# A change to a kernel

A Trainium2 kernel in raw Bass. Each change is traced through the code before it is run; then its result is given, and at the end why.

## The inputs

From the reference program:

~~~python
kernel_name = 'mk_conv_attn_hybrid_d2_conv_nchw128_r2_04ec46'
~~~

The reference program's inputs, by name, type and shape:

~~~text
x: float32 [8, 64, 32, 32]
L0_conv_offset_w: float32 [18, 64, 3, 3]
L0_conv_offset_b: float32 [18]
L0_conv_weight: float32 [64, 64, 3, 3]
L0_conv_bias: float32 [64]
L1_attn_w_q: float32 [1024, 64]
L1_attn_w_k: float32 [1024, 64]
L1_attn_w_v: float32 [1024, 64]
L1_attn_w_o: float32 [64, 1024]
L1_ffn_sigma: float32 [16]
L1_ffn_phi: float32 [2048, 16]
L1_ffn_M_u: float32 [4, 3, 64, 64]
L1_ffn_M_phi_plus: float32 [4, 16, 64, 64]
L1_ffn_M_phi_minus: float32 [4, 16, 64, 64]
L1_ffn_log_weights: float32 [4]
L1_ffn_gumbel: float32 [4]
~~~

## The kernel

This version passes the check below. Parts that the changes do not touch are left out, as marked.

~~~python
from contextlib import ExitStack
import numpy as np
import concourse.bass as bass
from concourse import mybir
F32 = mybir.dt.float32
BF16 = mybir.dt.bfloat16
F32R = mybir.dt.float32r
I32 = mybir.dt.int32
ALU = mybir.AluOpType
ACT = mybir.ActivationFunctionType
AX = mybir.AxisListType
P = 128
B, C, H, W = 8, 64, 32, 32
S = H * W
G = B // 2
# ... lines 16 to 18 left out
PIX = HP * HP
NCH = -(-PIX // P)
FRONT = HP + 1
HEADS, E = 16, 64
NPAIR = HEADS // 2
KF = 16
# ... lines 25 to 30 stand in the diff
class Names:
    pass
class Chain:
    def __init__(self, eng, sem, base=0):
        self.eng, self.sem, self.base, self.n = eng, sem, base, 0
    def __call__(self, ins):
        self.n += 1
        ins.then_inc(self.sem, 1)
        self.eng.wait_ge(self.sem, self.base + self.n)
def wait_apart(eng, sem, value, apart):
    eng.wait_ge(sem, value)
    eng.sem_inc(apart, 1)
def open_memory(nc, ctx, stage):
    def sb(name, shape, dt=F32):
        return ctx.enter_context(nc.sbuf_tensor(f"{stage}_{name}", shape, dt))
    def ps(name, shape, dt=F32):
        return ctx.enter_context(nc.psum_tensor(f"{stage}_{name}", shape, dt))
    def sem(name):
        return ctx.enter_context(nc.semaphore(f"{stage}_{name}"))
    return sb, ps, sem
def offsets_stage(nc, m, d):
    with ExitStack() as ctx:
        sb, ps, sem = open_memory(nc, ctx, "offsets")
# ... lines 54 to 81 left out
        s_w = sem("w")
        s_zero = sem("zero")
        s_dve = sem("dve")
# ... lines 85 to 87 left out
        s_sq = sem("sq")
# ... lines 89 to 99 left out
        with nc.Block() as block:
            @block.vector
            def _(dve):
                dve.memset(xpad[:, :, :], 0.0).then_inc(s_zero, 1)
                dve.memset(offw[:, :, :], 0.0).then_inc(s_zero, 1)
                dve.memset(zrow[:, :], 0.0).then_inc(s_zero, 1)
                dve.memset(m.IDX[:, B * NT:TILES, :], 0).then_inc(s_zero, 1)
                dve.memset(m.Wc[:, B * NT:TILES, :, :], 0.0).then_inc(s_zero, 1)
                dve.sem_inc(s_pixps, 3)
                dve.sem_inc(s_loop, 1)
                dve.sem_inc(s_offread, 1)
                dve.sem_inc(s_offS, 1)
                dve.sem_inc(s_pixT, 3)
        with nc.Block() as block:
            @block.sync
            def _(sp):
                for g in range(G):
                    sp.dma_start(m.X[:, g, :], d.x[2 * g:2 * g + 2].rearrange("b c h w -> (b c) (h w)")).then_inc(s_x, 16)
                sp.dma_start(pair_avg[:, :], d.pair_avg).then_inc(s_const, 16)
                for h in range(2):
                    sp.dma_start(offw[64 * h:64 * h + 64, :, 18 * h:18 * h + 18], d.offw).then_inc(s_w, 16)
                    sp.dma_start(offb[18 * h:18 * h + 18, :], d.offb).then_inc(s_w, 16)
# ... lines 122 to 124 left out
                sp.wait_ge(s_zero, 3)
                for corner in range(4):
                    shift = HP * (corner // 2) + corner % 2
                    for n, first in ((FRONT - shift, 0), (shift, FRONT - shift + B * PIX)):
                        if n:
                            sp.dma_start(d.table[first:first + n, corner, :], zrow[0:n, :]).then_inc(s_ends, 16)
                sp.wait_ge(s_ends, 6 * 16)
                with sp.Fori(0, G) as g:
                    sp.wait_ge(s_pixT, 3 * g + 3 + 3)
                    for corner in range(4):
                        shift = HP * (corner // 2) + corner % 2
                        rows = d.table[FRONT - shift:FRONT - shift + B * PIX].rearrange(
# ... lines 137 to 148 left out
            def _(dve):
                do = Chain(dve, s_dve)
# ... lines 151 to 172 left out
                N = 11
# ... lines 174 to 206 left out
                do = Chain(dve, s_dve, G * N + do.n)
# ... lines 208 to 215 left out
            def _(pe):
                pe.wait_ge(s_const, 64)
                pe.wait_ge(s_w, 64)
                pe.wait_ge(s_mv, 1)
                pe.matmul(psA[:, 0:G], pair_avg[:, :], dev[:, :], start=True, stop=True).then_inc(s_avg, 1)
                pe.wait_ge(s_sq, 1)
                pe.matmul(psA[:, G:2 * G], pair_avg[:, :], var[:, :], start=True, stop=True).then_inc(s_avg, 1)
# ... lines 223 to 247 left out
            def _(act):
                act.wait_ge(s_sq, 2)
                act.activation(dev[:, :], var[:, :], ACT.Sqrt).then_inc(s_std, 1)
                act.wait_ge(s_w, 64)
                with act.Fori(0, G) as g:
                    act.wait_ge(s_conv, g + 1)
                    act.wait_ge(s_offread, g + 1)
                    act.activation(offS[:, :].rearrange("p (a n) -> p a n", a=2), psO[0:36, :, :], ACT.Identity,
                                   bias=offb[:, :]).then_inc(s_offS, 1)
                    for k, w, n in ((0, 4, P), (1, 4, P), (2, 1, P), (2, 1, PIX - (NCH - 1) * P)):
                        if n == P:
                            act.wait_ge(s_pixps, 3 * g + k + 4)
                        if k == 0:
                            act.wait_ge(s_loop, g + 1)
                        first = 4 * k if n == P else NCH - 1
                        ins = act.activation(pixT[0:n, first:first + w, :].rearrange("p a b -> p (a b)"),
                                             psP[0:n, k, (first % 4) * P:(first % 4 + w) * P], ACT.Copy)
                        if k < 2 or n < P:
                            ins.then_inc(s_pixT, 1)
def deform_stage(nc, m, d):
    with ExitStack() as ctx:
        sb, ps, sem = open_memory(nc, ctx, "deform")
# ... lines 270 to 284 left out
        xT = sb("xT", [P, 2, P], F32R)
        xt = sb("xt", [P, 2, C])
# ... lines 287 to 292 stand in the diff
        s_xnT = sem("xnT")
        s_xh = sem("xh")
# ... lines 295 to 301 left out
        s_w = sem("w")
# ... lines 303 to 306 left out
        s_dve = sem("dve")
        s_apart = sem("apart")
        s_smp = sem("smp")
        s_smpT = sem("smpT")
        s_evac = sem("evac")
# ... lines 312 to 317 stand in the diff
                dve.memset(smpT[:, :, 4, :], 1.0).then_inc(s_ones, 1)
                dve.memset(m.T[:, 0, :, :], 0.0).then_inc(s_ones, 1)
                dve.memset(xt[:, :, 0:1], 1.0).then_inc(s_ones, 1)
                dve.sem_inc(s_st, 16)
                dve.sem_inc(s_xtst, 16)
                dve.sem_inc(s_gfree[0], 1)
                dve.sem_inc(s_gfree[1], 1)
                dve.sem_inc(s_smpT, 2)
                dve.sem_inc(s_evac, 2)
                dve.sem_inc(s_res, 2)
                dve.sem_inc(s_out, 2)
        with nc.Block() as block:
            @block.sync
            def _(sp):
                sp.dma_start(convw[:, 0:4, :], d.convw[0:512].rearrange("(k p) o -> p k o", p=P)).then_inc(s_w, 16)
                sp.dma_start(convw[0:64, 4, :], d.convw[512:576]).then_inc(s_w, 16)
                sp.dma_start(convw[64:65, 4, :], d.convb).then_inc(s_w, 16)
                sp.wait_ge(s_w, 48)
                for image, t0, n in ((0, 0, NT), (1, NT, FIRST - NT)):
                    sp.dma_start(xs[:, t0:t0 + n, :].rearrange("c t n -> c (t n)"),
# ... lines 338 to 343 stand in the diff
                for it in range(FIRST // 2):
                    image, t = divmod(2 * it, NT)
                    sp.wait_ge(s_xT, it + 1)
                    sp.dma_start(d.xn[image, :, t * P:(t + 2) * P],
# ... lines 348 to 353 stand in the diff
                sp.wait_ge(s_xs, 32)
            @block.gpsimd
            def _(pool):
                for it in range(FIRST // 2):
                    for r in range(2):
                        pool.wait_ge(s_gfree[r], it + 1)
                        pool.tensor_copy(idx[:, r, :], m.IDX[:, 2 * it + r, :]).then_inc(s_idx, 1)
                        pool.wait_ge(s_idx, 2 * it + r + 1)
                        for k in range(K2):
                            pool.indirect_dma_start(
                                gat[:, r, k, :, :].rearrange("p q c -> p (q c)"), None,
                                d.table.rearrange("r q c -> r (q c)"),
                                bass.IndirectOffsetOnAxis(idx[:, r, k:k + 1], 0)).then_inc(s_gath[r], 16)
            @block.vector
            def _(dve):
                dve.wait_ge(s_pw, 32)
# ... lines 370 to 375 stand in the diff
                        for r in range(2):
                            step = Chain(dve, s_dve, it * N + 2 * r)
# ... lines 378 to 380 left out
                            step(dve.tensor_tensor(v, v, w, ALU.mult))
                            step(dve.tensor_tensor(half[:, :, :, :].rearrange("p k q c -> p k (q c)"),
                                                   gat[:, r, :, 0:2, :].rearrange("p k q c -> p k (q c)"),
                                                   gat[:, r, :, 2:4, :].rearrange("p k q c -> p k (q c)"), ALU.add))
                            dve.sem_inc(s_gfree[r], 1)
# ... lines 386 to 391 stand in the diff
                            ins = dve.bn_stats(stats[:, r, :], m.T[:, t_of[r][0], t_of[r][1], :])
                        step(ins)
                        dve.sem_inc(s_apart, 1)
# ... lines 395 to 398 left out
                        dve.sem_inc(s_var, 1)
                        dve.wait_ge(s_std, it + 1)
                        step(dve.reciprocal(rstd[:, :], std[:, :]))
                        for r in range(2):
                            ins = dve.tensor_scalar(xn[:, r, :], m.T[:, t_of[r][0], t_of[r][1], :], mv[:, r, 0:1], rstd[:, r:r + 1],
                                                    ALU.subtract, ALU.mult)
                        ins.then_inc(s_xn, 1)
                        dve.wait_ge(s_xn, it + 1)
                        dve.wait_ge(s_xtst, 16 * it + 16)
                        dve.tensor_copy(xt[:, :, 1:C], xn[:, :, 1:C]).then_inc(s_xtl, 1)
# ... lines 409 to 414 stand in the diff
                pe.wait_ge(s_xs, 32)
                for it in range(FIRST // 2):
# ... lines 417 to 437 left out
            def _(act):
                for it in range(FIRST // 2):
                        for r in range(2):
                            n = it * 2 + r
                            act.wait_ge(s_smpT, n + 3)
                            act.wait_ge(s_res, n + 1)
                            act.activation(smpT[:, r, 0:4, :].rearrange("p k n -> p (k n)"), psT[:, r, 0, :], ACT.Copy)
                            act.activation(smpT[0:C, r, 4, :], psT[0:C, r, 1, 0:P], ACT.Copy).then_inc(s_evac, 1)
                        for r in range(2):
                            n = it * 2 + r
                            act.wait_ge(s_res, n + 3)
                            act.activation(m.T[:, 1 + n // NT, n % NT, :], psR[:, r, 0:C], ACT.Copy).then_inc(s_out, 1)
                        act.wait_ge(s_var, it + 1)
                        act.activation(std[:, :], var[:, :], ACT.Sqrt).then_inc(s_std, 1)
# ... lines 452 to 457 stand in the diff
K_AT, Q_AT = (0, 3), (1, 2)
# ... lines 459 to 476 left out
    i, k0, _ = MAX_OF[name][-1]
# ... lines 478 to 505 left out
    return sum((u[0] in BY_ACT) == by_act for _, _, u in units[:n])
# ... lines 507 to 509 left out
def columns(step):
# ... lines 511 to 517 left out
    first = S - P * tiles[0]
# ... lines 519 to 521 left out
def halves(step):
    cols = [(t, P * t, S) for t in STEPS[step]]
    if len(cols) == 1 and cols[0][0] < 4:
        t, c0, _ = cols[0]
        width = (S - c0) // 2
        first = HB if t == 3 else S - width
# ... lines 528 to 530 left out
        (t, c0, _), (t2, c2, _) = sorted(cols)
# ... lines 532 to 541 left out
OPENING = {}
for step in range(NS):
    for number, (part, _, first_col, _) in enumerate(halves(step)):
# ... lines 545 to 552 left out
def attention_stage(nc, m, d):
# ... lines 554 to 561 left out
    with ExitStack() as ctx:
        sb, ps, sem = open_memory(nc, ctx, "attention")
# ... lines 564 to 608 left out
        s_zero = sem("zero")
# ... lines 610 to 614 left out
        s_dve = sem("dve")
# ... lines 616 to 620 left out
        s_sum = sem("sum")
# ... lines 622 to 633 left out
        s_T = sem("T")
# ... lines 635 to 637 left out
            def _(sp):
                sp.dma_start(wv[:, :, :], d.wv).then_inc(s_wv, 16)
                sp.dma_start(wod[:, :, :], d.wo).then_inc(s_wv, 16)
                sp.dma_start(cosT[:, :], d.cos).then_inc(s_const, 16)
                sp.dma_start(sinT[:, :], d.sin).then_inc(s_const, 16)
                sp.dma_start(mask_f[:, :, :], d.masks).then_inc(s_const, 16)
                sp.wait_ge(s_wv, 32)
                sp.wait_ge(s_const, 48)
            @block.tensor
            def _(pe):
                pe.wait_ge(s_diff, 3)
                for h in range(HEADS):
                    ins = pe.matmul(pss[:, 0, C * h:C * h + C], wvd[:, h, :], wod[:, h, :], start=True, stop=True)
                ins.then_inc(s_wvo, 1)
            @block.scalar
            def _(act):
                act.wait_ge(s_init, 3)
                act.wait_ge(s_wvo, 1)
                act.activation(wo[:, :, 0:E], pss[:, 0, :].rearrange("p (h e) -> p h e", h=HEADS), ACT.Copy).then_inc(s_wvo, 1)
            @block.gpsimd
            def _(pool):
                pool.memset(wo[:, :, :], 0.0).then_inc(s_init, 1)
                pool.wait_ge(s_init, 1)
                for half in range(2):
                    pool.memset(wo[C * half:C * half + 1, :, E:E + 1], 1.0).then_inc(s_init, 1)
                    pool.wait_ge(s_init, 2 + half)
                pool.memset(probs[:, :], 1.0).then_inc(s_ones, 1)
# ... lines 665 to 690 left out
        with nc.Block() as block:
            @block.sync
            def _(sp):
# ... lines 694 to 697 left out
                def copy(pp, r, done):
# ... lines 699 to 701 left out
                    for n in range(2):
                        rows, others = slice(E * n, E * n + E), slice(E * (1 - n), E * (1 - n) + E)
# ... lines 704 to 707 left out
                    for n in range(2):
                        rows, others = slice(E * n, E * n + E), slice(E * (1 - n), E * (1 - n) + E)
# ... lines 710 to 774 left out
            def _(pe):
                def unit(h, u, slot, it, head=None):
# ... lines 777 to 794 left out
                    elif kind == "max":
                        if u in FIRST_USE:
                            pe.wait_ge(s_H, 8 * it + (4 * (k + 1) + FIRST_USE[u] + 3))
                        first = 0
                        for i, k0, nk in MAX_OF[u[1]]:
                            q, kt = (i % 4) * P, (k0 % 4) * P
                            width = max(nk * P, 2 * P)
                            for n in range(2):
                                rows = slice(E * n, E * n + E)
# ... lines 804 to 807 left out
                            if k0 + nk == i + 1:
                                for a in range(2):
                                    for n in range(2):
                                        rows = slice(E * n, E * n + E)
# ... lines 812 to 850 left out
                def pv(it, h, j, b=None):
# ... lines 852 to 857 left out
                    for n, (half, kt_, c0, c1) in enumerate(halves(j)):
                        q = poff[kt_] - P * kt_
                        first = (j, n) == OPENING[half, c0 // HB]
# ... lines 861 to 901 left out
            def _(act):
# ... lines 903 to 906 left out
                def unit(h, u, slot, n, it):
                    if u[0] == "S":
# ... lines 909 to 913 left out
                        act.activation(probs[:, pstep[j]:pstep[j] + width], pss[:, slot, lead:lead + width], ACT.Exp,
                                       scale=float(E) ** -0.5).then_inc(s_act, 1)
# ... lines 916 to 946 left out
            def _(dve):
# ... lines 948 to 954 left out
                def unit(h, u, slot, n, R, seen, before=None):
                    if u[0] not in BY_ACT:
                        dve.wait_ge(s_full, n + 1)
                    if u[0] == "max":
                        first = 0
# ... lines 960 to 978 left out
                def deform(op, it, k):
# ... lines 980 to 986 left out
                    elif op == "a":
# ... lines 988 to 991 left out
                        dve.tensor_tensor(smp[:, :].rearrange("p (k c) -> p k c", k=K2), v[:, :, 0:C], v[:, :, C:2 * C],
                                          ALU.add).then_inc(s_def, 1)
                    else:
# ... lines 995 to 999 left out
                        dve.sem_inc(s_apart, 1)
# ... lines 1001 to 1012 left out
                def spread(slot, n, it, k):
# ... lines 1014 to 1016 left out
                    dve.tensor_tensor(xT[C:P, k, :], pss[0:C, slot, 0:P], xT[0:C, k, :].bitcast(F32),
                                      ALU.subtract).then_inc(s_dve, 1)
# ... lines 1019 to 1035 left out
            def _(pool):
                def add(r, read, pair):
                    if not isinstance(pair, int) or 4 * pair + r > 1:
                        wait_apart(pool, s_low, 4 * pair + (r - 1), s_apart)
                    pool.wait_ge(s_dve, read)
                    pool.tensor_tensor(qk[:, r % 2, :], tA[:, r % 2, :], tB[:, r % 2, :], ALU.add).then_inc(s_sum, 1)
                def lower(r, pair):
                    if not isinstance(pair, int) or pair:
                        wait_apart(pool, s_ql if ROPE_OF[r][0] else s_dup, (64 if ROPE_OF[r][0] else KQ_COPIES) * pair, s_apart)
                    wait_apart(pool, s_sum, 4 * pair + r + 3, s_apart)
                    pool.wait_ge(s_H, 4 * pair + r + 3)
                    pool.tensor_tensor(nat_l[:, r, :], qk[:, r % 2, :], nat_h[:, r, :].bitcast(F32),
                                       ALU.subtract).then_inc(s_low, 1)
                def add_out(read, buffer, image, before):
                    wait_apart(pool, s_T, before + 2, s_apart)
                    wait_apart(pool, s_dve, read, s_apart)
                    t = m.T[:, image, :, :].rearrange("p t c -> p (t c)")
                    pool.tensor_tensor(t, t, scaled[:, buffer, :, :].rearrange("p t c -> p (t c)"),
                                       ALU.add).then_inc(s_T, 1)
# ... lines 1055 to 1088 left out
                                    add_out(it * DVE_BODY + (DVE_AHEAD + reads_before(ORDER, outs[h], False) + 1), h % 2,
                                            b + (c + CB - 1) // CB if h == 0 else b + 1, BODY_HEADS * it + h)
# ... lines 1091 to 1105 stand in the diff
        std = sb("std", [P, NT, 2])
        rstd = sb("rstd", [P, NT, 2])
        un = sb("un", [P, NT, 2, C])
        s_ln = sem("ln")
# ... lines 1110 to 1126 stand in the diff
                for b in range(2):
                    ins = dve.bn_stats(stats[:, t, b, :], m.T[:, 2 * g + (1 + b), t, :])
            step(ins)
            dve.sem_inc(s_apart, 1)
            for t in range(NT):
                for b in range(2):
                    ins = dve.bn_aggr(mv[:, t, b, :], stats[:, t, b, :])
            step(ins)
            step(dve.tensor_scalar(var[:, :, :], mv[:, :, :, 1], LN_EPS, None, ALU.add))
            dve.sem_inc(s_var, 1)
            dve.wait_ge(s_std, count + 1)
            step(dve.reciprocal(rstd[:, :, :], std[:, :, :]))
            for t in range(NT):
                for b in range(2):
                    ins = dve.tensor_scalar(un[:, t, b, :], m.T[:, 2 * g + (1 + b), t, :], mv[:, t, b, 0:1],
                                            rstd[:, t, b:b + 1], ALU.subtract, ALU.mult)
            ins.then_inc(s_un, 1)
# ... lines 1144 to 1262 stand in the diff
        up = sb("up", [P, 2, 2, 4, P], F32R)
        tz = sb("tz", [P, 2, 2, 2, P + HB + 1], F32R)
# ... lines 1265 to 1269 left out
        s_perm = sem("perm")
        s_traw = sem("traw")
        s_uTps = sem("uTps")
        s_uT = sem("uT")
# ... lines 1274 to 1279 left out
        s_mix = sem("mix")
# ... lines 1281 to 1284 left out
        def segment(c, rows=slice(0, P)):
            lo, hi, _ = SEGMENTS[c]
            return acc[rows, 4 * lo:4 * hi].rearrange("p (a n) -> p a n", a=4)
        with nc.Block() as block:
# ... lines 1289 to 1298 stand in the diff
                dve.sem_inc(s_fin, 1)
                dve.sem_inc(s_out, 16)
        with nc.Block() as block:
            @block.sync
            def _(sp):
                with sp.Fori(0, G) as g:
                    for k in range(KF):
                        sp.wait_ge(s_full, 64 * g + 4 * k + 4)
                        for part in range(2):
                            for odd in range(2):
                                at = ((part * KF + k) * 2 + odd) * PHI + (0 if odd else 1)
                                n = P + HB + odd
                                sp.dma_start(tz[:, k % 2, part, odd, 0:n].bitcast(F32),
                                             bass.AP(d.phis.tensor, at, [[1, P], [1, n]])).then_inc(s_tz[k % 2], 16)
                    sp.wait_ge(s_fin, g + 2)
                    sp.dma_start(d.out.rearrange("(g b) c h w -> g c b (h w)", b=2)[g],
                                 fin[:, :, :, :].rearrange("c b n a -> c b (n a)")).then_inc(s_out, 16)
# ... lines 1316 to 1328 stand in the diff
                        for e in range(4):
                            odd, p = e // 2, e % 2
                            pe.wait_ge(s_lo, 64 * g + 4 * k + e + 1)
                            src = p if not odd else 1 - p
                            off = P + (1 if odd and p == 1 else 0)
                            for n, (x, y) in enumerate(((0, 0), (0, 1), (1, 0))):
                                for a in range(4):
                                    first = min(P * a, HB - 2 * P)
                                    lag = off + first - P * a
                                    ins = pe.matmul(psE[:, e, first:HB], up[:, x, src, a, :],
                                                    tz[:, k % 2, y, odd, lag:lag + HB - first],
                                                    start=(n == 0 and a == 0), stop=(n == 2 and a == 3))
# ... lines 1341 to 1346 stand in the diff
                                    ins = pe.matmul(segment(c)[:, 2 * p.start:2 * p.stop, :],
                                                    mix[:, k, scales, odd, :, :].rearrange("p a c -> p (a c)"),
                                                    eo[:, k % 2, odd, p, :, lo:hi].rearrange("q a b n -> q (a b) n"),
                                                    start=False, stop=(k == KF - 1 and odd == 1), skip_group_check=True)
                        ins.then_inc(s_mix, 1)
# ... lines 1352 to 1384 left out
                    for k in range(KF):
                        conv(k)
                        if k:
                            mix_in(k - 1)
# ... lines 1389 to 1394 stand in the diff
                    act.wait_ge(s_upps, g + 1)
                    act.activation(up[:, 0, :, :, :].rearrange("p a b n -> p (a b n)"),
                                   psE[:, 2:4, :].rearrange("p a n -> p (a n)"), ACT.Copy).then_inc(s_up, 1)
                    for k in range(KF):
                        act.wait_ge(s_mix, KF * g + k + 1)
                        for e in range(4):
                            act.wait_ge(s_full, 64 * g + 4 * k + e + 9)
                            for b in range(2):
                                rows = slice(C * b, C * b + C)
                                ins = act.activation(eo[rows, k % 2, e // 2, e % 2, b, :], psE[rows, e, :], ACT.Copy,
                                                     scale=sig[rows, k:k + 1])
                            ins.then_inc(s_hi, 1)
                        if k == LN_AT:
                            std_of(act, g + 2)
                    act.wait_ge(s_mix, KF * g + KF + 2)
# ... lines 1410 to 1415 stand in the diff
                                      psE[:, 2:4, :].rearrange("p a n -> p (a n)"),
                                      up[:, 0, :, :, :].rearrange("p a b n -> p (a b n)").bitcast(F32),
                                      ALU.subtract).then_inc(s_upl, 1)
                    for k in range(KF):
                        for e in range(4):
                            dve.wait_ge(s_hi, 64 * g + 4 * k + e + 1)
                            for b in range(2):
                                rows, other = slice(C * b, C * b + C), slice(C * (1 - b), C * (1 - b) + C)
# ... lines 1424 to 1437 left out
def program(nc, a, out):
# ... lines 1439 to 1441 left out
    d.convb, d.w4, d.wo, d.sigma = a["convb"], a["w4"], a["wo"], a["sigma"]
    d.wv = a["wv"]
    d.logw, d.gumbel, d.mu, d.mpp = a["logw"], a["gumbel"], a["mu"], a["mpp"]
    d.mpm, d.phi, d.pair_avg, d.base = a["mpm"], a["phi"], a["pair_avg"], a["base"]
    d.rowbase, d.ident, d.cos, d.sin = a["rowbase"], a["ident"], a["cos"], a["sin"]
    d.perm, d.masks = a["perm"], a["masks"]
    d.table = nc.dram_tensor("table", (FRONT + B * PIX, 4, C), F32).ap()
    d.xn = nc.dram_tensor("xn", (B + 2, P, S), F32).ap()
# ... lines 1450 to 1459 stand in the diff
            sbc, _, _ = open_memory(nc, conv, "conv")
            m.Wc = sbc("Wc", [P, TILES, K2, 4])
# ... lines 1462 to 1469 left out
def constants():
# ... lines 1471 to 1492 left out
    for half in range(2):
        rows = np.arange(E * half, E * half + E)
# ... lines 1495 to 1500 left out
def layouts(i):
# ... lines 1502 to 1507 left out
    phi = i["L1_ffn_phi"][:S].reshape(HB, 2, KF).transpose(2, 1, 0)
    return dict(
# ... lines 1510 to 1517 left out
        sigma=i["L1_ffn_sigma"], logw=i["L1_ffn_log_weights"], gumbel=i["L1_ffn_gumbel"],
        mu=t(i["L1_ffn_M_u"].transpose(2, 0, 1, 3)), mpp=t(i["L1_ffn_M_phi_plus"].transpose(2, 0, 1, 3)),
        mpm=t(i["L1_ffn_M_phi_minus"].transpose(2, 0, 1, 3)),
        phi=t(np.pad(phi, ((0, 0), (0, 0), (2 * P, 0)))))
# ... lines 1522 to 1532 left out
~~~

## The check

Each version is built for the chip and then run in the instruction-level simulator with its race detector on. The run must end, and the outputs must be finite and agree with the reference within bounds. A version can fail by a data race, a semaphore race, a deadlock, NaN or inf, wrong values, a read of memory that it has not written, or a refusal by the build. The simulator fills memory that was never written with NaN and refuses most reads of bytes that still belong to an earlier tile. The race detector takes semaphore waits and drains, with what follows from them, as order. Queue order serves between TensorE's matmuls and transposes, except in the row-tile case below; on another engine it does not order a compute instruction's write after an earlier compute instruction's read, whatever the distance. It also counts as data races, when nothing orders them, two engines on one PSUM bank and 32-partition quadrant, reads included; two matmuls from different row tiles of one tiling mode into one bank and quadrant; and two Pool instructions in which different Q7 cores both read or both write the same 16 partitions, the cores being counted from each operand's start partition. A wait on an engine's compute instruction covers its earlier compute instructions. Most reads of SBUF or PSUM bytes last written under another tensor's name are refused, padding included.

## Change 1, to the kernel above

~~~diff
--- before.py
+++ after.py
@@ -25,6 +25,9 @@
 NSC = 4
 HB = 512
 MASKED = -1.0e30
+SEGMENTS = [(0, 64, 3), (64, 128, 2), (128, 256, 1), (256, 512, 0)]
+LN_AT = 8
+PHI = HB + 2 * P
 FIRST = 10
 TILES = B * NT + 12
 GN_EPS, LN_EPS = 1e-5, 1e-5
@@ -287,6 +290,41 @@
         wf = sb("wf", [P, NPAIR, 4 * P])
         ws = sb("ws", [P, 2, NPAIR, 4 * P], F32R)
         psX = ps("psX", [P, 2, P])
+        mp = sb("mp", [P, NSC, KF, C])
+        mm = sb("mm", [P, NSC, KF, C])
+        mu = sb("mu", [P, NSC, 3, C])
+        cumu = sb("cumu", [P, NSC, 3, C])
+        part = sb("part", [P, KF, C])
+        cum = sb("cum", [P, 2, KF, C])
+        mixed = sb("mixed", [P, 2, KF, 2, C], F32R)
+        phif = sb("phif", [P, KF * 2 * PHI // P])
+        phis = sb("phis", [P, 2, KF * 2 * PHI // P], F32R)
+        lw = sb("lw", [P, NSC])
+        gum = sb("gum", [P, NSC])
+        top = sb("top", [P, 2])
+        soft = sb("soft", [P, NSC])
+        hard = sb("hard", [P, NSC])
+        eq = sb("eq", [P, NSC])
+        open_ = sb("open_", [P, 1])
+        scale = sb("scale", [P, NSC])
+        sig_in = sb("sig_in", [P, KF])
+        sig_half = sb("sig_half", [P, KF])
+        s_small = sem("small")
+        s_phi = sem("phi")
+        s_phil = sem("phil")
+        s_phist = sem("phist")
+        s_mw = sem("mw")
+        s_soft = sem("soft")
+        s_ex = sem("ex")
+        s_sum = sem("sum")
+        s_sig = sem("sig")
+        s_mdve = sem("mdve")
+        s_cum = sem("cum")
+        s_mh = sem("mh")
+        s_ml = sem("ml")
+        s_mst = [sem("mst0"), sem("mst1")]
+        s_mu = sem("mu")
+        s_must = sem("must")
         s_var = sem("var")
         s_std = sem("std")
         s_xn = sem("xn")
@@ -312,6 +350,8 @@
         s_xs = sem("xs")
         s_res = sem("res")
         s_out = sem("out")
+        def mixes(it):
+            return range(2 * it - 2, 2 * it) if it else ()
         with nc.Block() as block:
             @block.vector
             def _(dve):
@@ -338,6 +378,15 @@
                                  d.x[image].rearrange("c h w -> c (h w)")[:, 0:n * P]).then_inc(s_xs, 16)
                 for h in range(2):
                     sp.dma_start(wf[C * h:C * h + C], d.w4.rearrange("g p n -> p g n")).then_inc(s_pw, 16)
+                sp.dma_start(phif[:, :], d.phi.rearrange("k o n -> (k o n)").rearrange("(p n) -> p n", p=P)).then_inc(s_phi, 16)
+                sp.dma_start(lw[:, :], d.logw.partition_broadcast(P)).then_inc(s_small, 16)
+                sp.dma_start(gum[:, :], d.gumbel.partition_broadcast(P)).then_inc(s_small, 16)
+                sp.dma_start(sig_in[:, :], d.sigma.partition_broadcast(P)).then_inc(s_sig, 16)
+                for h in range(2):
+                    rows = slice(C * h, C * h + C)
+                    sp.dma_start(mp[rows], d.mpp).then_inc(s_mw, 16)
+                    sp.dma_start(mm[rows], d.mpm).then_inc(s_mw, 16)
+                    sp.dma_start(mu[rows], d.mu).then_inc(s_mw, 16)
                 sp.wait_ge(s_wh, 2)
                 for h in range(2):
                     sp.dma_start(d.wsplit[:, :, h, :].rearrange("g p n -> p g n"), ws[:, h, :, :].bitcast(F32)).then_inc(s_wst, 16)
@@ -348,6 +397,23 @@
                                  xT[:, :, :].rearrange("p r n -> p (r n)").bitcast(F32)).then_inc(s_st, 16)
                     sp.wait_ge(s_xtl, it + 1)
                     sp.dma_start(d.xt[image, :, t:t + 2, :], xt[:, :, :]).then_inc(s_xtst, 16)
+                    if it == 0:
+                        sp.wait_ge(s_phil, 2)
+                        for h in range(2):
+                            sp.dma_start(d.phis[h].rearrange("(p n) -> p n", p=P), phis[:, h, :].bitcast(F32)).then_inc(s_phist, 16)
+                    for n in mixes(it):
+                        i, odd = divmod(n, 2)
+                        sp.wait_ge(s_ml, n + 1)
+                        sp.dma_start(d.mix.rearrange("k p i o h c -> p k i o h c")[:, :, i, odd],
+                                     mixed[:, odd].bitcast(F32)).then_inc(s_mst[odd], 16)
+                sp.wait_ge(s_mu, NSC)
+                sp.dma_start(d.mixu, cumu[:, :, :, :]).then_inc(s_must, 16)
+                sp.wait_ge(s_must, 16)
+                for odd in range(2):
+                    sp.wait_ge(s_mst[odd], 16 * NSC)
+                sp.wait_ge(s_phist, 32)
+                sp.wait_ge(s_sig, 16)
+                sp.wait_ge(s_small, 32)
                 sp.wait_ge(s_wst, 32)
                 sp.wait_ge(s_st, 8 * FIRST + 16)
                 sp.wait_ge(s_xtst, 8 * FIRST + 16)
@@ -370,6 +436,53 @@
                 dve.tensor_copy(ws[:, 0, :, :], wf[:, :, :]).then_inc(s_wh, 1)
                 dve.wait_ge(s_wh, 1)
                 dve.tensor_tensor(ws[:, 1, :, :], wf[:, :, :], ws[:, 0, :, :].bitcast(F32), ALU.subtract).then_inc(s_wh, 1)
+                def scales():
+                    do = Chain(dve, s_mdve)
+                    dve.wait_ge(s_phi, 16)
+                    dve.tensor_copy(phis[:, 0, :], phif[:, :]).then_inc(s_phil, 1)
+                    dve.wait_ge(s_phil, 1)
+                    dve.tensor_tensor(phis[:, 1, :], phif[:, :], phis[:, 0, :].bitcast(F32), ALU.subtract).then_inc(s_phil, 1)
+                    dve.wait_ge(s_small, 32)
+                    do(dve.tensor_tensor(lw[:, :], lw[:, :], gum[:, :], ALU.add))
+                    do(dve.tensor_reduce(top[:, 0:1], lw[:, :], AX.X, ALU.max))
+                    do(dve.tensor_scalar(lw[:, :], lw[:, :], top[:, 0:1], None, ALU.subtract))
+                    dve.sem_inc(s_ex, 1)
+                    dve.wait_ge(s_soft, 1)
+                    do(dve.tensor_reduce(top[:, 0:1], soft[:, :], AX.X, ALU.add))
+                    do(dve.reciprocal(top[:, 1:2], top[:, 0:1]))
+                    do(dve.tensor_scalar(soft[:, :], soft[:, :], top[:, 1:2], None, ALU.mult))
+                    do(dve.tensor_reduce(top[:, 0:1], soft[:, :], AX.X, ALU.max))
+                    do(dve.tensor_scalar(eq[:, :], soft[:, :], top[:, 0:1], None, ALU.is_equal))
+                    do(dve.memset(open_[:, :], 1.0))
+                    for i in range(NSC):
+                        do(dve.tensor_tensor(hard[:, i:i + 1], eq[:, i:i + 1], open_[:, :], ALU.mult))
+                        do(dve.tensor_tensor(open_[:, :], open_[:, :], hard[:, i:i + 1], ALU.subtract))
+                    do(dve.tensor_tensor(scale[:, :], hard[:, :], soft[:, :], ALU.subtract))
+                    do(dve.tensor_tensor(scale[:, :], scale[:, :], soft[:, :], ALU.add))
+                    dve.wait_ge(s_mw, 16 * 6)
+                    return do
+                def gathered(n):
+                    i, odd = divmod(n, 2)
+                    weight = scale[:, i:i + 1]
+                    do(dve.tensor_tensor(part[:, :, :], mp[:, i], mm[:, i], ALU.subtract if odd else ALU.add))
+                    if i:
+                        dve.scalar_tensor_tensor(out=cum[:, odd], in0=part[:, :, :], scalar=weight, in1=cum[:, odd],
+                                                 op0=ALU.mult, op1=ALU.add).then_inc(s_cum, 1)
+                    else:
+                        dve.tensor_scalar(cum[:, odd], part[:, :, :], weight, None, ALU.mult).then_inc(s_cum, 1)
+                    dve.wait_ge(s_cum, n + 1)
+                    if odd and i:
+                        dve.wait_ge(s_mu, i)
+                        dve.scalar_tensor_tensor(out=cumu[:, i], in0=mu[:, i], scalar=weight, in1=cumu[:, i - 1],
+                                                 op0=ALU.mult, op1=ALU.add).then_inc(s_mu, 1)
+                    elif odd:
+                        dve.tensor_scalar(cumu[:, 0], mu[:, 0], weight, None, ALU.mult).then_inc(s_mu, 1)
+                def lowered(n):
+                    odd = n % 2
+                    dve.wait_ge(s_mh, n + 1)
+                    dve.tensor_tensor(mixed[:, odd, :, 1, :], cum[:, odd], mixed[:, odd, :, 0, :].bitcast(F32),
+                                      ALU.subtract).then_inc(s_ml, 1)
+                    dve.wait_ge(s_ml, n + 1)
                 N = 8
                 for it in range(FIRST // 2):
                         t_of = [(1 + (2 * it + r) // NT, (2 * it + r) % NT) for r in range(2)]
@@ -386,6 +499,8 @@
                             dve.wait_ge(s_smpT, 2 * it + r + 1)
                             dve.tensor_tensor(smp[:, r, :].rearrange("p (k c) -> p k c", k=K2), half[:, :, 0, :],
                                               half[:, :, 1, :], ALU.add).then_inc(s_smp, 1)
+                        for n in mixes(it):
+                            gathered(n)
                         step = Chain(dve, s_dve, it * N + 4)
                         dve.wait_ge(s_out, 2 * it + 4)
                         for r in range(2):
@@ -409,6 +524,10 @@
                         dve.wait_ge(s_xh, it + 1)
                         dve.tensor_tensor(xT[C:P, :, :], psX[0:C, :, :], xT[0:C, :, :].bitcast(F32),
                                           ALU.subtract).then_inc(s_xT, 1)
+                        if it == 0:
+                            do = scales()
+                        for n in mixes(it):
+                            lowered(n)
             @block.tensor
             def _(pe):
                 pe.wait_ge(s_w, 48)
@@ -452,6 +571,19 @@
                         act.wait_ge(s_xnT, it + 1)
                         act.wait_ge(s_st, 16 * it + 16)
                         act.activation(xT[0:C, :, :], psX[0:C, :, :], ACT.Copy).then_inc(s_xh, 1)
+                        if it == 0:
+                            act.wait_ge(s_sig, 16)
+                            act.activation(sig_half[:, :], sig_in[:, :], ACT.Sqrt).then_inc(s_sig, 1)
+                            act.wait_ge(s_sig, 17)
+                            act.activation(m.sig[:, :], sig_half[:, :], ACT.Sqrt)
+                            act.wait_ge(s_ex, 1)
+                            act.activation(soft[:, :], lw[:, :], ACT.Exp).then_inc(s_soft, 1)
+                        for n in mixes(it):
+                            odd = n % 2
+                            act.wait_ge(s_cum, n + 1)
+                            if n >= 2:
+                                act.wait_ge(s_mst[odd], 16 * (n // 2))
+                            act.activation(mixed[:, odd, :, 0, :], cum[:, odd], ACT.Copy).then_inc(s_mh, 1)
 STEPS = [(0,), (7, 6), (4, 5), (2,), (3,), (1,)]
 NS = len(STEPS)
 ROPE_OF = ((0, 0), (1, 0), (1, 1), (0, 1))
@@ -1091,15 +1223,12 @@
                 add_out(NIT * DVE_BODY + (DVE_AHEAD + 1), 0, B, BODY_HEADS * NIT)
                 for x in range(3):
                     pool.wait_ge(s_gath[x], 96 * NIT + 48)
-SEGMENTS = [(0, 64, 3), (64, 128, 2), (128, 256, 1), (256, 512, 0)]
-LN_AT = 8
-PHI = HB + 2 * P
 def spectral_stage(nc, m, d):
     with ExitStack() as ctx:
         sb, ps, sem = open_memory(nc, ctx, "spectral")
         mix = sb("mix", [P, KF, NSC, 2, 2, C], F32R)
         mixu = sb("mixu", [P, 2, NSC, 3, P])
-        sig = sb("sig", [P, KF])
+        sig = m.sig
         stats = sb("stats", [P, NT, 2, 6])
         mv = sb("mv", [P, NT, 2, 2])
         var = sb("var", [P, NT, 2])
@@ -1110,17 +1239,10 @@
         s_var = sem("var")
         s_std = sem("std")
         s_un = sem("un")
-        s_phi = sem("phi")
-        s_small = sem("small")
-        s_part = sem("part")
-        s_cum = sem("cum")
-        s_mh = sem("mh")
-        s_w = sem("w")
         s_zero = sem("zero")
-        s_dve = sem("dve")
         s_apart = sem("apart")
-        s_sq = sem("sq")
-        s_ex = sem("ex")
+        s_mixu = sem("mixu")
+        s_mix_in = [sem(f"mix_in{q}") for q in range(KF // 4)]
         def norm(dve, g, count):
             step = Chain(dve, s_ln, 4 * count)
             for t in range(NT):
@@ -1144,119 +1266,6 @@
         def std_of(act, count):
             act.wait_ge(s_var, count)
             act.activation(std[:, :, :], var[:, :, :], ACT.Sqrt).then_inc(s_std, 1)
-        with ExitStack() as pre:
-            sbp, _, _ = open_memory(nc, pre, "mixing")
-            mp = sbp("mp", [P, NSC, KF, C])
-            mm = sbp("mm", [P, NSC, KF, C])
-            mu = sbp("mu", [P, NSC, 3, C])
-            part = sbp("part", [P, 2, KF, C])
-            cum = sbp("cum", [P, 2, KF, C])
-            phif = sbp("phif", [P, KF * 2 * PHI // P])
-            phis = sbp("phis", [P, 2, KF * 2 * PHI // P], F32R)
-            cumu = sbp("cumu", [P, 3, C])
-            lw = sbp("lw", [P, NSC])
-            gum = sbp("gum", [P, NSC])
-            top = sbp("top", [P, 2])
-            soft = sbp("soft", [P, NSC])
-            hard = sbp("hard", [P, NSC])
-            eq = sbp("eq", [P, NSC])
-            open_ = sbp("open_", [P, 1])
-            w = sbp("w", [P, NSC])
-            sig4 = sbp("sig4", [P, KF])
-            with nc.Block() as block:
-                @block.sync
-                def _(sp):
-                    sp.dma_start(lw[:, :], d.logw.partition_broadcast(P)).then_inc(s_small, 16)
-                    sp.dma_start(gum[:, :], d.gumbel.partition_broadcast(P)).then_inc(s_small, 16)
-                    sp.dma_start(sig[:, :], d.sigma.partition_broadcast(P)).then_inc(s_small, 16)
-                    sp.dma_start(phif[:, :], d.phi.rearrange("k o n -> (k o n)").rearrange("(p n) -> p n", p=P)).then_inc(s_phi, 16)
-                    for h in range(2):
-                        rows = slice(C * h, C * h + C)
-                        sp.dma_start(mp[rows], d.mpp).then_inc(s_w, 16)
-                        sp.dma_start(mm[rows], d.mpm).then_inc(s_w, 16)
-                        sp.dma_start(mu[rows], d.mu).then_inc(s_w, 16)
-                    sp.wait_ge(s_w, 16 * 6)
-                    sp.wait_ge(s_small, 48)
-                    sp.wait_ge(s_phi, 18)
-                    for h in range(2):
-                        sp.dma_start(d.phis[h].rearrange("(p n) -> p n", p=P), phis[:, h, :].bitcast(F32)).then_inc(s_phi, 16)
-                    sp.wait_ge(s_phi, 50)
-                @block.gpsimd
-                def _(pool):
-                    pool.memset(mixu[:, :, :, :, :], 0.0).then_inc(s_zero, 1)
-                    pool.wait_ge(s_w, 16 * 6)
-                    pool.wait_ge(s_zero, 1)
-                    for n in range(2 * NSC):
-                        i, odd = divmod(n, 2)
-                        if n >= 2:
-                            pool.wait_ge(s_cum, n - 1)
-                        pool.tensor_tensor(part[:, odd], mp[:, i], mm[:, i], ALU.subtract if odd else ALU.add).then_inc(s_part, 1)
-                @block.scalar
-                def _(act):
-                    std_of(act, 1)
-                    act.wait_ge(s_small, 48)
-                    act.activation(sig4[:, :], sig[:, :], ACT.Sqrt).then_inc(s_sq, 1)
-                    act.wait_ge(s_sq, 1)
-                    act.activation(sig[:, :], sig4[:, :], ACT.Sqrt).then_inc(s_sq, 1)
-                    act.wait_ge(s_ex, 1)
-                    act.activation(soft[:, :], lw[:, :], ACT.Exp).then_inc(s_sq, 1)
-                    for n in range(2 * NSC):
-                        i, odd = divmod(n, 2)
-                        act.wait_ge(s_cum, n + 1)
-                        act.activation(mix[:, :, i, odd, 0, :], cum[:, odd], ACT.Copy).then_inc(s_mh, 1)
-                @block.vector
-                def _(dve):
-                    do = Chain(dve, s_dve)
-                    dve.wait_ge(s_phi, 16)
-                    dve.tensor_copy(phis[:, 0, :], phif[:, :]).then_inc(s_phi, 1)
-                    dve.wait_ge(s_phi, 17)
-                    dve.tensor_tensor(phis[:, 1, :], phif[:, :], phis[:, 0, :].bitcast(F32), ALU.subtract).then_inc(s_phi, 1)
-                    norm(dve, 0, 0)
-                    dve.wait_ge(s_small, 48)
-                    do(dve.tensor_tensor(lw[:, :], lw[:, :], gum[:, :], ALU.add))
-                    do(dve.tensor_reduce(top[:, 0:1], lw[:, :], AX.X, ALU.max))
-                    do(dve.tensor_scalar(lw[:, :], lw[:, :], top[:, 0:1], None, ALU.subtract))
-                    dve.sem_inc(s_ex, 1)
-                    dve.wait_ge(s_sq, 3)
-                    do(dve.tensor_reduce(top[:, 0:1], soft[:, :], AX.X, ALU.add))
-                    do(dve.reciprocal(top[:, 1:2], top[:, 0:1]))
-                    do(dve.tensor_scalar(soft[:, :], soft[:, :], top[:, 1:2], None, ALU.mult))
-                    do(dve.tensor_reduce(top[:, 0:1], soft[:, :], AX.X, ALU.max))
-                    do(dve.tensor_scalar(eq[:, :], soft[:, :], top[:, 0:1], None, ALU.is_equal))
-                    do(dve.memset(open_[:, :], 1.0))
-                    for i in range(NSC):
-                        do(dve.tensor_tensor(hard[:, i:i + 1], eq[:, i:i + 1], open_[:, :], ALU.mult))
-                        do(dve.tensor_tensor(open_[:, :], open_[:, :], hard[:, i:i + 1], ALU.subtract))
-                    do(dve.tensor_tensor(w[:, :], hard[:, :], soft[:, :], ALU.subtract))
-                    do(dve.tensor_tensor(w[:, :], w[:, :], soft[:, :], ALU.add))
-                    dve.wait_ge(s_zero, 1)
-                    dve.wait_ge(s_w, 16 * 6)
-                    def lower(n):
-                        i, odd = divmod(n, 2)
-                        dve.wait_ge(s_mh, n + 1)
-                        do(dve.tensor_tensor(mix[:, :, i, odd, 1, :], cum[:, odd], mix[:, :, i, odd, 0, :].bitcast(F32),
-                                             ALU.subtract))
-                    for n in range(2 * NSC):
-                        i, odd = divmod(n, 2)
-                        dve.wait_ge(s_part, n + 1)
-                        if i:
-                            dve.scalar_tensor_tensor(out=cum[:, odd], in0=part[:, odd], scalar=w[:, i:i + 1],
-                                                     in1=cum[:, odd], op0=ALU.mult, op1=ALU.add).then_inc(s_cum, 1)
-                        else:
-                            dve.tensor_scalar(cum[:, odd], part[:, odd], w[:, 0:1], None, ALU.mult).then_inc(s_cum, 1)
-                        if odd:
-                            if i:
-                                do(dve.scalar_tensor_tensor(out=cumu[:, :, :], in0=mu[:, i], scalar=w[:, i:i + 1],
-                                                            in1=cumu[:, :, :], op0=ALU.mult, op1=ALU.add))
-                            else:
-                                do(dve.tensor_scalar(cumu[:, :, :], mu[:, i], w[:, 0:1], None, ALU.mult))
-                            for h in range(2):
-                                rows = slice(C * h, C * h + C)
-                                ins = dve.tensor_copy(mixu[rows, h, i, :, 0:C], cumu[rows])
-                            do(ins)
-                        if n:
-                            lower(n - 1)
-                    lower(2 * NSC - 1)
         perm = sb("perm", [P, 2, 2, P])
         traw = sb("traw", [P, NT, 2, C])
         uT = sb("uT", [P, 2 + S])
@@ -1289,10 +1298,16 @@
             @block.sync
             def _(sp):
                 sp.dma_start(perm[:, :, :, :], d.perm).then_inc(s_perm, 16)
-                sp.wait_ge(s_perm, 16)
+                sp.wait_ge(s_zero, 1)
+                for h in range(2):
+                    rows = slice(C * h, C * h + C)
+                    sp.dma_start(mixu[rows, h, :, :, 0:C], d.mixu[rows]).then_inc(s_mixu, 16)
+            @block.gpsimd
+            def _(pool):
+                pool.memset(mixu[:, :, :, :, :], 0.0).then_inc(s_zero, 1)
             @block.vector
             def _(dve):
-                dve.memset(uT[:, 0:2], 0.0).then_inc(s_zero, 1)
+                dve.memset(uT[:, 0:2], 0.0).then_inc(s_perm, 1)
                 dve.sem_inc(s_full, 8)
                 dve.sem_inc(s_lo, 4)
                 dve.sem_inc(s_mix, 2)
@@ -1316,13 +1331,23 @@
                 sp.wait_ge(s_out, 16 * G + 16)
             @block.gpsimd
             def _(pool):
-                with pool.Fori(0, G) as g:
-                    pool.wait_ge(s_mix, KF * g + 2)
+                def raw(first):
                     for b in range(2):
-                        ins = pool.tensor_copy(traw[:, :, b, :], m.T[:, 2 * g + (1 + b), :, :])
+                        ins = pool.tensor_copy(traw[:, :, b, :], m.T[:, first + b, :, :])
                     ins.then_inc(s_traw, 1)
+                raw(1)
+                for q in range(KF // 4):
+                    if q > 1:
+                        pool.wait_ge(s_mix, 4 * q - 5)
+                    pool.dma_start(mix[:, 4 * q:4 * q + 4].rearrange("p k i o h c -> p k (i o h c)").bitcast(F32),
+                                   d.mix.rearrange("k p i o h c -> p k (i o h c)")[:, 4 * q:4 * q + 4]).then_inc(s_mix_in[q], 16)
+                with pool.Fori(0, G - 1) as g:
+                    pool.wait_ge(s_mix, KF * g + (KF + 2))
+                    raw(2 * g + 3)
             @block.tensor
             def _(pe):
+                pe.wait_ge(s_perm, 17)
+                pe.wait_ge(s_mixu, 32)
                 with pe.Fori(0, G) as g:
                     def conv(k):
                         pe.wait_ge(s_tz[k % 2], 64 * KF // 2 * g + 64 * (k // 2) + 64)
@@ -1341,6 +1366,8 @@
                             ins.then_inc(s_full, 1)
                     def mix_in(k):
                         pe.wait_ge(s_lo, 64 * g + 4 * k + 8)
+                        if k % 4 == 0:
+                            pe.wait_ge(s_mix_in[k // 4], 16)
                         for odd in range(2):
                             for c, (lo, hi, scales) in enumerate(SEGMENTS):
                                 for p in ((slice(0, 2),) if hi - lo <= P else (slice(0, 1), slice(1, 2))):
@@ -1389,6 +1416,7 @@
                     mix_in(KF - 1)
             @block.scalar
             def _(act):
+                std_of(act, 1)
                 with act.Fori(0, G) as g:
                     act.wait_ge(s_uTps, g + 1)
                     act.activation(uT[:, 2:2 + S], psE[:, 0:2, :].rearrange("p a n -> p (a n)"), ACT.Copy).then_inc(s_uT, 1)
@@ -1410,6 +1438,7 @@
                     act.activation(low[:, :], acc[C:P, :], ACT.Copy).then_inc(s_low, 1)
             @block.vector
             def _(dve):
+                norm(dve, 0, 0)
                 with dve.Fori(0, G) as g:
                     dve.wait_ge(s_up, g + 1)
                     dve.tensor_tensor(up[:, 1, :, :, :].rearrange("p a b n -> p (a b n)"),
@@ -1450,10 +1479,13 @@
     d.xt = nc.dram_tensor("xt", (B + 2, P, NT, C), F32).ap()
     d.wsplit = nc.dram_tensor("wsplit", (NPAIR, P, 2, 4 * P), F32).ap()
     d.phis = nc.dram_tensor("phis", (2, KF * 2 * PHI), F32).ap()
+    d.mix = nc.dram_tensor("mix", (KF, P, NSC, 2, 2, C), F32).ap()
+    d.mixu = nc.dram_tensor("mixu", (P, NSC, 3, C), F32).ap()
     m = Names()
     with ExitStack() as ctx:
         sb, ps, sem = open_memory(nc, ctx, "kept")
         m.ident = sb("ident", [P, P])
+        m.sig = sb("sig", [P, KF])
         m.tiles = sb("T", [P, (B + 1) * NT + FIRST, C])
         m.T = m.tiles[:, 0:(B + 1) * NT, :].rearrange("p (b t) c -> p b t c", t=NT)
         with ExitStack() as conv:
~~~

### Trace

1. Hunks in order.
- `SEGMENTS`, `LN_AT`, `PHI` move to the top of the module.
- Deform gains SBUF tiles (`mp` … `sig_half`) and semaphores `s_small` … `s_must`, plus `mixes(it)`.
- Deform SP: loads of phi, weights and sigma; stores to `d.phis`, `d.mix`, `d.mixu`; final waits.
- Deform DVE: `scales`, `gathered`, `lowered`, called in the loop.
- Deform ACT: sqrt twice into `m.sig`, exp into `soft`, high parts into `mixed`.
- Spectral: `sig = m.sig`, semaphores dropped, the whole `pre` block removed.
- Spectral opening block: `mixu` zeroed by Pool and filled by DMA; the `uT` memset now increments `s_perm`.
- Spectral main block: Pool `raw` and four loads of `mix`; new PE waits; `std_of(act, 1)` and `norm(dve, 0, 0)` before the loops.
- `program`: `d.mix`, `d.mixu`, `m.sig`.

2. Does deform still fit? New bytes per partition: `mp`, `mm`, `mixed` 16384 each; `mu`, `cumu` 3072 each; `part` 4096; `cum` 8192; `phif` 768; `phis` 1536; small ones under 300. That is about 70 KB. Printed neighbours are `wf` 16384 and `ws` 32768; `m.tiles` has 82*64*4 = 20992, and `Wc` 76*36*4 = 10944. `gat`, by its uses, is about 18.4 KB. With plausible sizes for `half`, `smp`, `smpT`, `xs` the sum is near 195 KB, against the roughly 208 KiB (212992 bytes) that the Trainium skill's SBUF page calls usable. The declarations at 270 to 284 are left out, so an exact total cannot be formed; nothing printed exceeds the limit.

3. Trip counts: FIRST // 2 = 5. `mixes` gives nothing, (0,1), (2,3), (4,5), (6,7): all 8 = 2*NSC.

4. Can trip 0 deadlock? SP queues every load before `sp.wait_ge(s_wh, 2)`. ACT issues `s_xh`, then waits `s_sig` 16, then `s_ex` 1. DVE passes `s_xh`, issues `s_xT`, then enters `scales`, needing `s_phi` 16 and `s_small` 32, both from already queued DMAs. It raises `s_ex`, then waits `s_soft` 1, which ACT's exp supplies. SP meanwhile waits `s_phil` 2, raised earlier in `scales`. No cycle.

5. `s_sig` mixes a DMA and ACT: can 16 or 17 be met another way? ACT's +1 is issued only after `act.wait_ge(s_sig, 16)`, and the DMA gives 16 in all. So 16 means the load and 17 the first sqrt. `s_small` (32), `s_mw` (96) and `s_phist` (32) are each waited only at their full totals.

6. Is `m.sig` safely complete, having no increment? Exp follows it on ACT with `s_soft`, DVE waits that, and ACT later waits `s_cum`, which descends from it. Under the stated rule, a wait on a compute instruction covers earlier compute instructions on that engine.

7. DVE reuse, n = 0: `do` writes `part` and waits; `cum[:, 0]` is written and `dve.wait_ge(s_cum, 1)` follows. n = 1 overwrites `part` only after that wait, so the earlier read is finished. For n = 2, `cum[:, 0]` is rewritten in trip 2, after `lowered(0)` waited `s_mh` 1 (ACT's read) and `s_ml` 1 (its own read). n = 7 likewise follows `lowered(5)`. `do` is a local of the DVE function, set in trip 0 before `gathered` first runs in trip 1.

8. `cumu`: i = 0 at n = 1 uses `tensor_scalar`; i = 1 at n = 3 waits `s_mu` 1 before reading `cumu[:, 0]`; i = 3 waits 3. SP's `s_mu` wait of 4 therefore covers the last slice. `scale` is written under `do`; all operands start at partition 0, so the vector page's two-quadrant hazard does not arise.

9. `mixed`: ACT n = 2 waits `s_mst[0]` 16, the DMA of n = 0; n = 6 waits 48, three DMAs. Does one semaphore carry two DMAs in flight? The n = 2 store needs `s_ml` 3, behind ACT's wait on the n = 0 store, so one is outstanding per parity. This meets the Trainium skill's DMA warning about a shared semaphore. DVE writes the low half after `s_mh`, hence after the same wait. SP closes with 64 on each.

10. Later-trip deadlock: ACT in trip 2 needs `s_mst[0]` 16. SP issues it in trip 1 after `s_ml` 1, from DVE's trip 1 `lowered(0)`, which needs only ACT's trip 1 `s_mh`. DVE's `lowered(2)` waits ACT. The chain always steps back, never round.

11. Shapes. The destination `[:, :, i, odd]` of `p k i o h c` is [128,16,2,64], equal to `mixed[:, odd]`. The load takes `[:, 4q:4q+4]` with rows of 4*2*2*64 = 1024 on both sides. Both use an F32 bitcast, so no cast is asked of SP's hardware path. q = 0..3 writes every k of `mix`. Both DRAM tensors are complete before deform's SP ends, through `s_mst` and `s_must` 16.

12. Opening block: SP waits `s_zero` 1, the Pool memset, then writes columns 0:64 of `mixu` for both halves. Columns 64 and up, and the off-diagonal rows, keep zero as the removed copies left them. SP no longer waits `s_perm`, so DMAs may outlive the block; does the reader wait? `pe.wait_ge(s_perm, 17)` needs the 16 and the `uT` memset together, and `pe.wait_ge(s_mixu, 32)` needs both halves. No printed line waits `s_zero` for 2; the PE lines left out cannot be checked.

13. `norm(dve, 0, 0)` now runs beside PE. DVE waits `s_std` 1, and ACT's first line `std_of(act, 1)` waits `s_var` 1: no cycle. Does PE wait for `un`? The deciding lines 1352 to 1384 are left out. The loop body is one runtime body and each norm raises `s_un` once, so an affine wait adequate for group 1 (value 2) is g+1, which is 1 for group 0. That supports the order without printing it.

14. Pool: `raw(1)` reads images 1 and 2; no earlier reader of `traw` exists, and `norm` also only reads `m.T`. The loop of 3 trips waits 16g+18, then copies 2g+3: image 3 after group 0, image 7 after group 2, the same points as the old 16g+2 at g+1. Both copies start at partition 0, so cores do not overlap.

15. Pool pacing: `s_mix` starts at 2. q = 2 needs 3, after `mix_in(0)`, which needs q = 0. q = 3 needs 7, after `mix_in(4)`, which needs q = 1, already issued without a wait. `mix_in(8)` needs q = 2. No cycle. PE waits each `s_mix_in[k // 4]` at 16 before its first read; the semaphores are separate, and no later write to `mix` exists.

16. Removed `s_part`, `s_w`, `s_dve`, `s_sq`, `s_small`: every visible use in spectral left with the block. New `s_sum` in deform is unused and harmless.

17. Weighing: no fault follows from the printed lines. The riskiest new access is PE's read of `mix` while Pool DMAs are arriving, closed by `pe.wait_ge(s_mix_in[k // 4], 16)`; the `mixed` reuse is closed by `act.wait_ge(s_mst[odd], 16 * (n // 2))`. Remaining doubt lies in deform's unseen allocations and the unseen `s_un` wait. The forecast is a pass.

Verdict before the run: it passes the check (chance of passing: 86 in 100).

### Result

The version passed the check.

## Why change 1 passed

A near version failed with a semaphore race:

~~~text
SemaphoreRace: Activation (I-1410) waits for semaphore $133 deform_mst >= 16, which can be met by SP (I-536) (incremented it to 16) and also by SP (I-538) (incremented it to 32): on hardware the wait may pass after either.
~~~

From that version to this one:

~~~diff
--- before.py
+++ after.py
@@ -323,5 +323,5 @@
         s_mh = sem("mh")
         s_ml = sem("ml")
-        s_mst = sem("mst")
+        s_mst = [sem("mst0"), sem("mst1")]
         s_mu = sem("mu")
         s_must = sem("must")
@@ -406,9 +406,10 @@
                         sp.wait_ge(s_ml, n + 1)
                         sp.dma_start(d.mix.rearrange("k p i o h c -> p k i o h c")[:, :, i, odd],
-                                     mixed[:, odd].bitcast(F32)).then_inc(s_mst, 16)
+                                     mixed[:, odd].bitcast(F32)).then_inc(s_mst[odd], 16)
                 sp.wait_ge(s_mu, NSC)
                 sp.dma_start(d.mixu, cumu[:, :, :, :]).then_inc(s_must, 16)
                 sp.wait_ge(s_must, 16)
-                sp.wait_ge(s_mst, 32 * NSC)
+                for odd in range(2):
+                    sp.wait_ge(s_mst[odd], 16 * NSC)
                 sp.wait_ge(s_phist, 32)
                 sp.wait_ge(s_sig, 16)
@@ -582,5 +583,5 @@
                             act.wait_ge(s_cum, n + 1)
                             if n >= 2:
-                                act.wait_ge(s_mst, 16 * n - 16)
+                                act.wait_ge(s_mst[odd], 16 * (n // 2))
                             act.activation(mixed[:, odd, :, 0, :], cum[:, odd], ACT.Copy).then_inc(s_mh, 1)
 STEPS = [(0,), (7, 6), (4, 5), (2,), (3,), (1,)]
~~~

The easiest place to break is the reuse of `mixed[:, odd]`: ACT overwrites the high half for n while SP's store of n-2 may still be reading it. `act.wait_ge(s_mst[odd], 16 * (n // 2))` keeps it right.

Each parity has its own semaphore. For n = 2 ACT waits for 16 on `s_mst[0]`, which only the store of n = 0 has raised. The next store on that semaphore, n = 2, needs `s_ml` 3. That follows `s_mh` 3, which ACT raises after this very wait. So one store per semaphore is in flight: the waits are 16, 32 and 48, and the total of 64 is SP's final `16 * NSC`.

The near version put both parities on one `s_mst`. At n = 2 it waited `16 * n - 16` = 16 while the stores of n = 0 and n = 1 could both be in flight. The message names that wait, on `deform_mst >= 16`, as one that either of two SP increments can meet.

The deciding rule stands in the Trainium skill's DMA page and in the message: two DMAs in flight on one semaphore can fill each other's count, so each in-flight slot that is waited for alone needs its own. The chip was not run.

The trace in hindsight. Step 9 decided it: it asked whether one semaphore carried two DMAs in flight and closed that with `s_ml` 3.

Step 11's "no cast is asked of SP's hardware path" is true of the store but does not reach the load of `mix`, which is issued by `pool.dma_start`, the software path. That load is F32 to F32 as well.

Step 2's "plausible sizes" and step 13's affine guess for `s_un` rest on left-out lines; step 12 left unseen PE lines open. The pass settles these for the checker: the space fits, and no race was reported on `un` or `s_zero`. Step 17 put the `mix` loads first and the `mixed` reuse second; the near version broke at the second.

To carry over. When two alternating buffers are stored by DMA and a writer waits for the older store, check that each wait's count can be reached only by that store; a semaphore shared by both buffers lets the other store's increments meet it, unless they are ordered after the wait or after the increments it counts.
